# A change to a kernel

A Trainium2 kernel in raw Bass. Each change is traced through the code before it is run; then its result is given, and at the end why.

## The inputs

From the reference program:

~~~python
kernel_name = 'mk_conv_preact_d2_conv_nchw64_r2_6f18e0'
~~~

The reference program's inputs, by name, type and shape:

~~~text
x: float32 [8, 32, 80, 80]
L0_conv_w_off: float32 [18, 32, 3, 3]
L0_conv_b_off: float32 [18]
L0_conv_w_dcn: float32 [32, 32, 3, 3]
L0_conv_b_dcn: float32 [32]
L0_conv_gamma: float32 [32]
L0_conv_beta: float32 [32]
L0_conv_run_mean: float32 [32]
L0_conv_run_var: float32 [32]
L1_conv_w_om1: float32 [27, 32, 3, 3]
L1_conv_b_om1: float32 [27]
L1_conv_w_dcn1: float32 [32, 32, 3, 3]
L1_conv_bn1_g: float32 [32]
L1_conv_bn1_b: float32 [32]
L1_conv_bn1_m: float32 [32]
L1_conv_bn1_v: float32 [32]
L1_conv_w_om2: float32 [27, 32, 3, 3]
L1_conv_b_om2: float32 [27]
L1_conv_w_dcn2: float32 [32, 32, 3, 3]
L1_conv_bn2_g: float32 [32]
L1_conv_bn2_b: float32 [32]
L1_conv_bn2_m: float32 [32]
L1_conv_bn2_v: float32 [32]
~~~

## The kernel

This version passes the check below. Parts that the changes do not touch are left out, as marked.

~~~python
import numpy as np
import concourse.bass as bass
from concourse import mybir
from contextlib import ExitStack
from collections import namedtuple
B, C, H, W = 8, 32, 80, 80
HALVES, IMG = 2, 4
PAIRS = 4
P = IMG * C
R2 = 2 * C
TAPS, GROUPS, TPG = 9, 3, 3
PW = W + 2
LEAD = PW + 2
ITS, BT = 9, 6
# ... lines 15 to 22 left out
NT = W // TS
TILES = NT * NT
UNITS = 4
IDXS = UNITS * TAPS
XL = 26 * 256
DENSE = 26
SH = 5
RUN = SH * R2
# ... lines 31 to 33 left out
GBUF = 3
TAPB = 3
PREP = 13
# ... lines 37 to 39 left out
CHUNKS = 4
STRIPS, SROWS, SCOLS, SFIRST = 12, 4, 64, 16
WY = 10
# ... lines 43 to 49 stand in the diff
TAPW1 = WY1 * C
L0, C1, C2 = 0, 1, 2
NO = {L0: 18, C1: 27, C2: 27}
# ... lines 53 to 56 left out
Step = namedtuple("Step", "seg t q u v po i n prep before closes ahead wg drain built")
Round = namedtuple("Round", "g s k u v built pairs")
ALL = tuple(range(TILES))
REST = tuple(t for t in ALL if t // NT in (0, 4) or t % NT == 4)
GATHERED = [tuple(t for t in ALL if p not in C1_ROWS or t % NT == 4
                  or not C1_ROWS[p][0] <= t // NT * TS < C1_ROWS[p][1]) for p in range(PAIRS)]
HALF_STRIPS = [(C1_ROWS[p][1] - C1_ROWS[p][0]) // 2 if p in C1_ROWS else 0 for p in range(PAIRS)]
def build_program(nc, x, w_off, b_off, w_dcn, par, ident_d, base_y_d, base_x_d, bbase_d, out):
# ... lines 65 to 69 left out
    wtabs = [nc.dram_tensor(f"wtab{h}", (2 * WENT, R2), f32, kind="Internal") for h in range(HALVES)]
    tables = [nc.dram_tensor(f"table{g}", (2 * ENTRIES, R2), f32, kind="Internal").ap() for g in range(2 * PAIRS)]
    ctx = ExitStack()
    with ctx:
# ... lines 74 to 84 left out
        SUM = sb("SUM", [128, 2, TAPS, C])
# ... lines 86 to 101 left out
        OFFS = sb("OFFS", [128, 2, 128])
        SAMP = sb("SAMP", [TPG * C, 2, GROUPS, 128])
        T1 = sb("T1", [P, 2, 256])
        TB = [sb(f"TB{i}", [128, 2, BT * R2]) for i in range(NTB)]
        IDENT = sb("IDENT", [128, 128])
# ... lines 107 to 120 left out
        def spare(at, n, rows_=128):
            return PADS[1][0:rows_, 5120 + at:5120 + at + n]
        def lent(at, n, rows_=128):
# ... lines 124 to 127 left out
        XT1 = {p: lent(0, lent_at(p), W).rearrange("p (b y c) -> p b y c", b=2, c=C) for p in C1_ROWS}
        TX1F = {p: [lent(lent_at(p) + 1152 * i, 1152, W) for i in range(2)] for p in C1_ROWS}
        TX1 = {p: [t.rearrange("p (k n) -> p k n", k=TAPS) for t in TX1F[p]] for p in C1_ROWS}
        TY1 = {p: lent(lent_at(p) + 2304, IDXS * WY1).rearrange("p (n w) -> p n w", w=WY1) for p in C1_ROWS}
        shared = [lent(4992, WY1 * TPG * C), arena(5468, WY1 * TPG * C)]
        alone = [arena(2268 + i * WY1 * TPG * C, WY1 * TPG * C) for i in range(2)]
        PRODS1 = {p: [t.rearrange("p (w c) -> p w c", w=WY1) for t in (alone if p == PAIRS - 1 else shared)] for p in C1_ROWS}
# ... lines 135 to 138 left out
        NEGP1, ONE1, IOTA1 = CONST1[0:W, 0:1], CONST1[0:W, 1:2], CONST1[:, 2:2 + WY1]
# ... lines 140 to 144 left out
        OFFX = spare(1320, 256).rearrange("p (s n) -> p s n", s=2)
# ... lines 146 to 153 left out
        PXP = spare(1576, 256, 1)
        IOTA = sb("IOTA", [128, WY])[:, :]
        BOFFX = sb("BOFFX", [128, 1])
# ... lines 157 to 160 left out
        BOFF = [sb(f"BOFF{s}", [128, 1]) for s in (L0, C1, C2)]
        WDCN = sb("WDCN", [TPG * C, 3, GROUPS, C])
        PAR = sb("PAR", [P, NPAR])
        SCL = sb("SCL", [P, 3])
        SHF = sb("SHF", [P, 3])
# ... lines 166 to 168 left out
        GNS = sb("GNS", [P, HALVES])
        GNB = sb("GNB", [P, HALVES])
        GN2 = sb("GN2", [P, HALVES])
        BTP = [ps(f"BTP{i}", [128, 512]) for i in range(2)]
        OFFC = ps("OFFC", [128, 512])
        OFFT = ps("OFFT", [128, 512])
        RED = [ps(f"RED{i}", [128, 512]) for i in range(2)]
# ... lines 176 to 196 left out
        prod_used = sem("prod_used")
# ... lines 198 to 223 left out
        tx1_loaded = [sem(f"tx1_loaded{i}") for i in range(2)]
        tx1_abs = sem("tx1_abs")
        tx1_ready = sem("tx1_ready")
        taps1 = sem("taps1")
        weighted1 = sem("weighted1")
        xt1_psum = sem("xt1_psum")
        xt1_evac = [sem("xt1_evac_s"), sem("xt1_evac_v")]
# ... lines 231 to 237 left out
                self.mask_ready = sem(p + "mask_ready")
                self.prep_v = sem(p + "prep_v")
# ... lines 240 to 243 left out
                self.summed = sem(p + "summed")
                self.reduced = sem(p + "reduced")
                self.samp_ready = sem(p + "samp_ready")
                self.projected = sem(p + "projected")
                self.out_read = sem(p + "out_read")
# ... lines 249 to 251 left out
        main = Pipe("")
# ... lines 253 to 255 left out
        DSEG = [Seg(main, "d", L0, p, DENSE * p, p // 2, None, None, range(DENSE)) for p in range(PAIRS)]
        C1_TILES = sum(len(t) for t in GATHERED)
        GSEG = ([Seg(main, "g", C1, p, sum(len(t) for t in GATHERED[:p]), p // 2, (2, 0)[p // 2], p, GATHERED[p]) for p in range(PAIRS)]
                + [Seg(main, "g", C2, p, C1_TILES + len(REST) * p, (2, 0)[p // 2], None, PAIRS + p, REST) for p in range(PAIRS)])
# ... lines 260 to 263 left out
        HALF = sum(HALF_STRIPS)
        U_C2 = PAIRS * DENSE + C1_TILES + HALF
        V_C2 = UNITS * (PAIRS * DENSE + C1_TILES) + 2 * HALF
        WG_C2 = 12 * PAIRS * DENSE + 6 * HALF
        PREPS_C2 = PAIRS * DENSE + C1_TILES + HALF // 2 + 2
        def following(seg):
            if seg.kind == "c":
                return None
            line = DSEG if seg.kind == "d" else SSEG if seg.kind == "s" else GSEG if seg.z is main else FSEG[seg.p // 2]
            at = line.index(seg) + 1
            if at == len(line) or (seg.z is not main):
                return None
            return line[at]
# ... lines 277 to 290 left out
        def strip_row(seg, t):
            return (C1_ROWS[seg.p][0] if seg.kind == "c" else SFIRST) + SROWS * t
# ... lines 293 to 295 left out
        def column_groups(p):
            first, end = C1_ROWS[p]
            r0, r1 = first - 1 - BELOW1, end + 1 + WY1 - 1 - BELOW1
            return r0, [(r, min(8, r1 - r)) for r in range(r0, r1, 8)]
        def column_evacs(p, half):
            return sum((len(column_groups(j)[1]) + 1 - half) // 2 for j in C1_ROWS if j <= p)
# ... lines 302 to 316 left out
        def out_slot(seg, po):
            return OUT[0][:, po * 256:(po + 1) * 256] if seg.z is main and seg.s == C2 else OUT[po][:, 0:256]
# ... lines 319 to 324 left out
        def tile(seg, t):
            return seg.tiles[t] if isinstance(t, int) else t
        def loop(eng, on, count, slots, n0, u0, v0):
            z = slots[0].seg.z
            assert len(slots) % 2 == 0
# ... lines 330 to 373 stand in the diff
            return (seg.first + t) % 2
        def slots_of(kinds, gseg, at, dseg, at_d):
            res = []
# ... lines 377 to 384 left out
        KB = {("w", 0): 0, ("t", 0): 1, ("w", 1): 2}
# ... lines 386 to 393 left out
        def builds_of(on, c, its, kb, seg, windows):
            for i in its:
                on.build_step(kb, i, seg, windows, halves=c.half, upto=c.pairs)
            c.built += len(its)
        def schedule(eng, on):
# ... lines 399 to 422 left out
            for p in C1_ROWS:
                g, s = GSEG[p], CSEG[p]
                on.columns1(p, c.built, c.half)
                c.pairs = p
# ... lines 427 to 445 stand in the diff
            strips_and_tiles(on, c.n, c.u)
        def strips_and_tiles(on, n, u):
            on.calibrate(n)
            on.prepare(SSEG[0], 0, 0, n, 0)
            n += 1
            built = ITS * (KB["t", PAIRS] + 1)
            on.columns(0, built, 0)
            on.first_strip()
            for p in range(PAIRS):
                g, s = GSEG[PAIRS + p], SSEG[p]
                before = None
                for k in range(STRIPS):
# ... lines 458 to 462 left out
                    gprep = next_gathered(g, k, n)
                    n += gprep is not None
                    on.round_(now, before, sprep, gprep, k == STRIPS - 1)
                    before, u = now, u + 2
                    if p + 1 < PAIRS and k < ITS:
# ... lines 468 to 470 left out
                        built += 1
                if p + 1 < PAIRS:
                    on.columns(p + 1, built, s.first + STRIPS)
# ... lines 474 to 480 stand in the diff
            return (g.first + t - C1_TILES) % GBUF
        def next_gathered(seg, t, n):
            t += 2
# ... lines 484 to 501 left out
        def general_path(eng, on):
            k = 6
            on.restore()
            for h in range(HALVES):
                n = u = 0
                for i, seg in enumerate(FSEG[h]):
# ... lines 508 to 514 left out
                        on.finished(u, seg.z)
                    builds(on, range(ITS), KB_GENERAL + 6 * h + i, seg, False)
                    for q in range(2):
# ... lines 518 to 529 stand in the diff
            eng.wait_ge(flag_ready, 1)
            with eng.register("flag") as flag:
# ... lines 532 to 546 left out
        def _(sp):
# ... lines 548 to 617 left out
            def load_half(seg, t, im):
                h = seg.first + t
                sp.wait_ge(xo1_stored, 64 * (h // 2 + 1))
                if h:
                    sp.wait_ge(taps1, 18 * (h - 1) + 9 * (im + 1))
                src = bass.AP(xo1[h // 2 % 2], (t % 2 * 2 + im) * TAPS * 128, [[0, W], [1, TAPS * 128]])
                sp.dma_start(TX1F[seg.p][im], src).then_inc(tx1_loaded[im], 16)
            class on:
# ... lines 626 to 640 left out
                def consume_dense(step):
                    seg, t = step.seg, step.t
                    if t == DENSE - 1 and following(seg) is None:
                        return
# ... lines 645 to 656 stand in the diff
                    if seg is DSEG[0] and t == 0:
                        windows_ready(0)
# ... lines 659 to 680 left out
                def consume(step):
                    pass
# ... lines 683 to 756 left out
        def _(pe):
            class on:
# ... lines 759 to 811 left out
                def prepare(*prep):
                    on.convolve(*prep)
                    on.turn_offsets(*prep)
# ... lines 815 to 831 left out
                def turn_offsets(seg, t, q, n, md):
                    m_out = 2 * NO[seg.s]
                    pe.wait_ge(seg.z.off_evac, n + 1)
                    pe.sem_inc(pe_go, 1)
                    if paired(seg, t):
                        offs = OFFX[:, 0, :] if seg.kind == "s" else OFFS[:, int(seg.kind == "c"), :]
                        np_ = 64 + m_out
                        nc.tensor.transpose(OFFT[:, 0:np_], offs[0:np_, :], IDENT[0:np_, 0:np_]).then_inc(seg.z.off_tr, 1)
                        return
                    for tt in range(2):
                        last = nc.tensor.transpose(OFFT[:, tt * m_out:(tt + 1) * m_out], OFFS[0:m_out, tt, :], IDENT[0:m_out, 0:m_out])
                    last.then_inc(seg.z.off_tr, 1)
                def convolve_within(seg, t, q, n, md):
                    pe.wait_ge(seg.z.off_evac, n)
                    on.convolve_halves(seg, t, q, n, md)
# ... lines 847 to 876 left out
                def turn_within(seg, t, q, n, md, masks):
                    if masks is None:
                        pe.wait_ge(seg.z.prep_v, PREP * n)
                    elif seg.kind == "s":
                        pe.wait_ge(seg.z.mask_ready, masks)
# ... lines 882 to 887 stand in the diff
                    pe.wait_ge(z.samp_ready, step.v + 2 * tt + 1 + 3)
                    if tt == 0:
                        pe.wait_ge(z.out_read, step.u + 2 if z is main and seg.s == C2 else step.u + 1)
                    for gr in range(GROUPS):
                        for im in range(2):
                            at = seg.p % 2 * R2 + im * C
                            last = nc.tensor.matmul(out_slot(seg, step.po)[at:at + C, tt * 128:(tt + 1) * 128], WDCN[:, seg.s, gr, :],
                                                    SAMP[:, im, gr, :], start=(gr == 0), stop=(gr == GROUPS - 1))
                            if gr == GROUPS - 1:
                                last.then_inc(z.projected, 1)
                def consume(step):
# ... lines 899 to 914 left out
                def consume_dense(step):
                    z, prep = step.seg.z, step.prep
                    for b in range(UNITS):
                        pe.wait_ge(z.samp_ready, step.v + b + 1)
                        for gr in range(GROUPS):
# ... lines 920 to 924 left out
                            last.then_inc(prod_used, 1)
                            if b == 2 and gr == 1:
                                on.project_images(step, 0)
                        if prep and b == 0:
                            on.convolve(*prep)
# ... lines 930 to 975 stand in the diff
                    pe.wait_ge(main.out_read, U_C2 + 2)
                    pe.wait_ge(weighted1, 18 * HALF)
                    for e in tb_evac:
                        pe.wait_ge(e, ITS * (KB["t", PAIRS] + 1))
                    pe.wait_ge(strip_setup, 6)
                    nc.tensor.transpose(BTP[0][0:1, 0:128], CHK[:, 0:1], IDENT[:, :]).then_inc(strip_turned, 1)
                    nc.tensor.matmul(BTP[1][0:2 * 27, 0:1], ROWS[1], IDENT[0:1, 0:1], start=True, stop=True)
                    nc.tensor.matmul(BTP[1][64:64 + 2 * 27, 0:1], ROWS[1], IDENT[0:1, 0:1], start=True, stop=True).then_inc(strip_turned, 1)
# ... lines 984 to 1096 left out
        def _(act):
            class on:
                def norm(k, h, half, src, u=None, z=main):
# ... lines 1100 to 1106 left out
                    nc.scalar.activation(interior(ps_, h, 0, H // 2), src, ACT.Identity,
                                         bias=GNB[ps_, h:h + 1], scale=GNS[ps_, h:h + 1]).then_inc(normed_s, 1)
# ... lines 1109 to 1123 left out
                def columns1(p, built, halves):
                    if halves:
                        act.wait_ge(taps1, 18 * halves)
                    start = sum(len(column_groups(j)[1]) for j in C1_ROWS if j < p)
                    r0, groups = column_groups(p)
                    for j, (row, count) in list(enumerate(groups))[0::2]:
# ... lines 1130 to 1143 stand in the diff
                    on.mask(*prep)
                def take_offsets(seg, t, q, n, md):
                    if seg.kind == "d":
                        act.wait_ge(seg.z.off_tr, n + 1)
                        if past(n, 1):
                            act.wait_ge(seg.z.prep_v, PREP * n)
                        nc.scalar.activation(Q[:, :, :].rearrange("p (tt im k) two -> p tt im (k two)", tt=2, im=2),
                                             turned(seg, t), ACT.Copy).then_inc(seg.z.prep_v, 2)
                def offsets(seg, t, q, n, md):
# ... lines 1153 to 1159 left out
                    offs, bias = (OFFX[:, 0, :], BOFFX) if seg.kind == "s" else (OFFS[:, int(seg.kind == "c"), :], BOFF[seg.s])
# ... lines 1161 to 1168 left out
                def mask(seg, t, q, n, md):
                    if seg.kind == "d" or seg.s == L0:
                        return
                    if seg.kind == "g":
                        act.wait_ge(seg.z.prep_v, PREP * n + 2)
                    else:
                        act.wait_ge(seg.z.off_tr, n + 1)
                        act.wait_ge(seg.z.prep_v, PREP * n)
                    to = MASKS if seg.kind == "s" else MASK
                    done_ = {"g": seg.z.mask_ready, "c": mask1, "s": strip_mask}[seg.kind]
                    nc.scalar.activation(to[:, :, :].rearrange("p (tt im) k -> p tt im k", tt=2),
# ... lines 1180 to 1193 stand in the diff
                    elif s == C1:
                        nc.scalar.activation(pad_tile(seg, t), flat4(out_tile(seg, po)), ACT.Gelu,
                                             bias=SHF[ps_, s:s + 1], scale=SCL[ps_, s:s + 1]).then_inc(z.out_read, 1)
                    else:
                        act.wait_ge(z.tile_done, u + 1)
                        nc.scalar.activation(T1[ps_, po], out_tile(seg, po), ACT.Relu,
                                             bias=SHF[ps_, s:s + 1], scale=SCL[ps_, s:s + 1]).then_inc(z.out_read, 1)
# ... lines 1201 to 1269 left out
                def consume(step):
                    seg, t, u, po, prep = step.seg, step.t, step.u, step.po, step.prep
                    z, s, ps_, h = seg.z, seg.s, rows(seg.p), seg.p // 2
                    if s == C2:
                        act.wait_ge(z.tile_done, u + 1)
                        nc.scalar.activation(flat4(T1[ps_, po]), x_tile(seg, t), ACT.Identity,
                                             bias=GN2[ps_, h:h + 1], scale=GNS[ps_, h:h + 1]).then_inc(z.ident_ready, 1)
                    for b in range(UNITS):
                        act.wait_ge(z.reduced, UNITS * step.i + b + 1 + 2)
# ... lines 1279 to 1286 stand in the diff
                    else:
                        on.finish(step)
                    if prep:
                        on.mask(*prep)
                def consume_dense(step):
                    prep = step.prep
                    for b in range(UNITS):
                        act.wait_ge(prod_used, step.wg + 3 * b + 3 + GROUPS)
                        on.samples(step, b)
                        if prep and b == 0:
# ... lines 1297 to 1313 stand in the diff
                act.sem_inc(z.samp_ready, 2)
                act.sem_inc(z.out_read, 2)
            act.wait_ge(setup_v, 3)
# ... lines 1317 to 1320 left out
        def _(dve):
            done = [0]
# ... lines 1323 to 1330 left out
            class on:
# ... lines 1332 to 1419 left out
                    def after(k):
                        dve.wait_ge(prep_v, n0 + k)
# ... lines 1422 to 1465 left out
                def prepare(seg, t, q, n, md):
# ... lines 1467 to 1473 left out
                    if seg.kind == "s":
                        for part in range(3):
                            on.prepare_strip(part, seg, t, q, n, md)
                        return
# ... lines 1478 to 1483 stand in the diff
                    n0 = PREP * n
                    def after(k):
                        dve.wait_ge(prep_v, n0 + k)
# ... lines 1487 to 1491 left out
                    ty, tx = tile(seg, t) // NT, tile(seg, t) % NT
# ... lines 1493 to 1504 left out
                    after(6)
                    nc.vector.tensor_tensor(out=QF[:, :, :], in0=QF[:, :, :], in1=above[:, :, :], op=ALU.subtract).then_inc(prep_v, 1)
                    after(7)
# ... lines 1508 to 1513 stand in the diff
                    elif past(md, 2):
                        dve.wait_ge(z.summed, UNITS * (md - 1) + UNITS)
                    nc.vector.tensor_tensor(out=IDX[:, q, :].rearrange("p (s n) -> p s n", s=2),
# ... lines 1517 to 1521 left out
                def weigh(seg, t, q, n, md):
# ... lines 1523 to 1525 left out
                    def after(k):
                        dve.wait_ge(prep_v, PREP * n + k)
# ... lines 1528 to 1630 left out
                def scale(z, m, q, b):
                    dve.wait_ge(z.gathered[b], 16 * TAPS * (m + 1))
                    slots = G[:, b].rearrange("p k (s c) -> p (k s) c", s=CORNERS)
                    nc.vector.tensor_tensor(out=slots, in0=slots,
                                            in1=WEIGHTS[q][:, b * TAPS:(b + 1) * TAPS, :].rearrange("p k s -> p (k s)").unsqueeze(2).to_broadcast([128, TAPS * CORNERS, C]),
                                            op=ALU.mult).then_inc(z.scaled, 1)
                def halve(z, m, b):
                    g = G[:, b]
                    dve.wait_ge(z.scaled, UNITS * m + b + 1)
                    nc.vector.tensor_tensor(out=g[:, :, 0:2 * C], in0=g[:, :, 0:2 * C], in1=g[:, :, 2 * C:],
                                            op=ALU.add).then_inc(z.halved, 1)
                def sum_up(z, m, b):
                    g = G[:, b]
                    dve.wait_ge(z.halved, UNITS * m + b + 1)
                    dve.wait_ge(z.reduced, UNITS * m + b + 1)
                    nc.vector.tensor_tensor(out=SUM[:, b % 2], in0=g[:, :, 0:C], in1=g[:, :, C:2 * C],
                                            op=ALU.add).then_inc(z.summed, 1)
# ... lines 1648 to 1699 left out
                def consume(step):
                    seg, u, po, m = step.seg, step.u, step.po, step.i
                    z = seg.z
                    dve.wait_ge(z.prep_v, PREP * step.n)
                    for b in range(UNITS):
# ... lines 1705 to 1740 stand in the diff
                    if seg.s == C1:
                        dve.sem_inc(z.tile_done, 1)
                    elif seg.kind == "s":
                        x = x_strip(seg, t)
                        nc.vector.tensor_tensor(out=x, in0=x, in1=strip4(T1[ps_, po]), op=ALU.add).then_inc(z.tile_done, 1)
                    elif seg.kind == "d":
                        x = x_flat(seg, t)
                        nc.vector.tensor_tensor(out=x, in0=x, in1=T1[ps_, po], op=ALU.add).then_inc(z.tile_done, 1)
# ... lines 1749 to 1751 left out
                def consume_dense(step):
                    d, prep = step.i, step.prep
                    dve.wait_ge(main.prep_v, PREP * step.n)
                    for b in range(UNITS):
# ... lines 1756 to 1759 left out
                        for gr in range(GROUPS):
                            dve.wait_ge(prod_used, step.wg + (GROUPS if step.drain and b == 0 else 3 * b + gr + 1))
                            for j in range(TPG):
                                w9 = W9[:, step.q, b * TAPS + TPG * gr + j, :].rearrange("p (dy dx) -> p dy dx", dy=3)
                                last = nc.vector.tensor_tensor(
                                    out=PROD[gr][:, :, j * C:(j + 1) * C].rearrange("p (dy dx) c -> p dy dx c", dy=3),
                                    in0=win[:, gr:gr + 3, j:j + 3, :], in1=w9.unsqueeze(3).to_broadcast([128, 3, 3, C]), op=ALU.mult)
                            last.then_inc(prod, 1)
# ... lines 1768 to 1775 stand in the diff
                        on.finish(step.seg, step.t, step.u, step.po)
                def check(strips):
# ... lines 1778 to 1824 left out
        return nc.dram_tensor(name, v.shape, f32, kind="ExternalInput").ap()
# ... lines 1826 to 1846 left out
~~~

## The check

Each version is built for the chip and then run in the instruction-level simulator with its race detector on. The run must end, and the outputs must be finite and agree with the reference within bounds. A version can fail by a data race, a semaphore race, a deadlock, NaN or inf, wrong values, a read of memory that it has not written, or a refusal by the build. The simulator fills memory that was never written with NaN and refuses most reads of bytes that still belong to an earlier tile.

## Change 1, to the kernel above

~~~diff
--- before.py
+++ after.py
@@ -43,7 +43,7 @@
 TAPW = WY * C
 MARGIN, LOWEST, HIGHEST = 3.5, -14, 6
 MIXED = ("gd" * 4 + "gdd") * 2 + "gd"
-MIXED_C = ("gddgddgc" * 2) * 3 + "gdd"
+MIXED_C = "gddgdfd" * 4 + "gddgddfd" * 2
 WBUILD = range(0, 5), range(5, 9)
 C1_ROWS = {1: (32, 48), 2: (32, 48), 3: (32, 64)}
 WY1, BELOW1 = 15, 6
@@ -330,44 +330,52 @@
             for slot_ in slots:
                 assert slot_.t0 + 2 + slot_.dt * (count - 1) < len(slot_.seg.tiles)
             with eng.Fori(0, count) as j:
-                before = None
+                before = ()
                 for i, slot_ in enumerate(slots):
                     seg, t, k = slot_.seg, slot_.t0 + slot_.dt * j, len(slots) * j + i
                     n = n0 + k
                     u, v, po = u0 + k, v0 + UNITS * k, (u0 + i) % 2
                     prep = (seg, t + 2, slot_.q, n, seg.first + t + 2)
                     on.consume(Step(seg, t, slot_.q, u, v, po, seg.first + t, n, prep, before, i + 1 == len(slots), None, 0, False, 0))
-                    before = (seg, t, u, po)
+                    before = ((seg, t, u, po),)
             k = count * len(slots)
             return n0 + k, u0 + k, v0 + UNITS * k
-        def mix(on, c, kinds, gseg, at, dseg, at_d, cseg, at_c):
-            before = None
+        def mix(on, c, kinds, gseg, at, dseg, at_d, cseg, at_c, then=""):
+            before = ()
             for i, kind in enumerate(kinds):
-                seg = {"g": gseg, "d": dseg, "c": cseg}[kind]
-                t = {"g": at, "d": at_d, "c": at_c}[kind] + kinds[:i].count(kind)
-                prep = ahead = None
-                if kind == "c":
-                    if t % 2 and t + 1 < len(seg.tiles):
-                        prep = (seg, t // 2 + 1, 0, c.n, seg.first // 2 + t // 2 + 1)
+                seg = dseg if kind == "d" else gseg
+                done = sum(k == "d" if kind == "d" else k != "d" for k in kinds[:i])
+                t = done + (at_d if kind == "d" else at)
+                halves = at_c + kinds[:i + 1].count("f")
+                ahead = (cseg, halves) if (kinds + then)[i + 1:i + 2] == "f" else None
+                closes = i + 1 == len(kinds)
+                seg2, t2 = seg, t + 2
+                if t2 >= len(seg.tiles):
+                    seg2, t2 = following(seg), t2 - len(seg.tiles)
+                prep = seg2 and (seg2, t2, buffer_of(seg2, t2), c.n, seg2.first + t2)
+                step = Step(seg, t, buffer_of(seg, t), c.u, c.v, c.u % 2, seg.first + t, c.n, prep, before, closes,
+                            ahead, c.wg, c.drain, c.built)
+                before = ((seg, t, c.u, c.u % 2),)
+                c.n += prep is not None
+                if kind == "f":
+                    k = halves - 1
+                    prep = None
+                    if k % 2 and k + 1 < len(cseg.tiles):
+                        prep = (cseg, k // 2 + 1, 0, c.n, cseg.first // 2 + k // 2 + 1)
+                    half = Step(cseg, k, 0, c.u + 1, c.v, 1 - c.u % 2, cseg.first + k, c.n, prep, (), closes, None, c.wg, False, c.built)
+                    on.consume_both(step, half)
+                    before += ((cseg, k, c.u + 1, 1 - c.u % 2),)
+                    c.n += prep is not None
+                    c.half += 1
+                elif kind == "d":
+                    on.consume_dense(step)
                 else:
-                    seg2, t2 = seg, t + 2
-                    if t2 >= len(seg.tiles):
-                        seg2, t2 = following(seg), t2 - len(seg.tiles)
-                    prep = seg2 and (seg2, t2, buffer_of(seg2, t2), c.n, seg2.first + t2)
-                if kinds[i + 1:i + 2] == "c":
-                    ahead = (cseg, at_c + kinds[:i].count("c"))
-                step = Step(seg, t, buffer_of(seg, t), c.u, c.v, c.u % 2, seg.first + t, c.n, prep, before, i + 1 == len(kinds),
-                            ahead, c.wg, c.drain, c.built)
-                {"g": on.consume, "d": on.consume_dense, "c": on.consume_half}[kind](step)
-                before = (seg, t, c.u, c.u % 2)
-                c.n += prep is not None
-                c.u += 1
-                c.v += 2 if kind == "c" else UNITS
+                    on.consume(step)
+                c.u += 2 if kind == "f" else 1
+                c.v += 6 if kind == "f" else UNITS
                 if kind != "g":
-                    c.wg += 6 if kind == "c" else 12
-                    c.drain = kind == "c"
-                if kind == "c":
-                    c.half += 1
+                    c.wg += 6 if kind == "f" else 12
+                    c.drain = kind == "f"
         def buffer_of(seg, t):
             if seg.tiles is REST:
                 return slot(seg, t)
@@ -427,19 +435,21 @@
                 on.prepare(s, 0, 0, c.n, s.first // 2)
                 c.n += 1
                 if p < PAIRS - 1:
-                    mix(on, c, MIXED_C, g, 0, DSEG[p + 1], 0, s, 0)
+                    mix(on, c, MIXED_C, g, 0, DSEG[p + 1], 0, s, 0, "f")
                     if p == 2:
                         on.dense_done(c.u)
                     on.norm(3 + p, (p + 1) // 2, (p + 1) % 2, None, c.u)
-                    for k in range(2):
-                        mix(on, c, "gc", g, 19 + k, None, 0, s, 6 + k)
-                        builds_of(on, c, WBUILD[k], KB["t", p + 1], GSEG[p + 1], False)
+                    mix(on, c, "f", g, 18, None, 0, s, 6, "f")
+                    builds_of(on, c, WBUILD[0], KB["t", p + 1], GSEG[p + 1], False)
+                    mix(on, c, "f", g, 19, None, 0, s, 7)
+                    builds_of(on, c, WBUILD[1], KB["t", p + 1], GSEG[p + 1], False)
+                    mix(on, c, "g", g, 20, None, 0, s, 8)
                 else:
                     on.finished(ENDS[0])
-                    for k in range(3):
-                        mix(on, c, "gcgc", g, 2 * k, None, 0, s, 2 * k)
+                    for k, kinds in enumerate(("gf", "ff", "ff")):
+                        mix(on, c, kinds, g, 2 * k, None, 0, s, max(0, 2 * k - 1), "f")
                         builds_of(on, c, range(3 * k, 3 * k + 3), KB["t", PAIRS], GSEG[PAIRS], False)
-                    mix(on, c, "gc" * 10 + "g", g, 6, None, 0, s, 6)
+                    mix(on, c, "f" * 11, g, 6, None, 0, s, 5)
                 ENDS[p] = c.u
             on.unlend(c.half)
             assert (c.n, c.u, c.v, c.wg, c.half) == (PREPS_C2, U_C2, V_C2, WG_C2, HALF)
@@ -474,7 +484,7 @@
                 else:
                     on.check(s.first + STRIPS)
                 gprep = next_gathered(g, STRIPS, n)
-                on.consume(Step(g, STRIPS, slot(g, STRIPS), u, V_C2 + UNITS * (u - U_C2), u % 2, g.first + STRIPS, n, gprep, None, True, None, 0, False, 0))
+                on.consume(Step(g, STRIPS, slot(g, STRIPS), u, V_C2 + UNITS * (u - U_C2), u % 2, g.first + STRIPS, n, gprep, (), True, None, 0, False, 0))
                 n, u = n + (gprep is not None), u + 1
             on.pair_done(PAIRS - 1)
         def slot(g, t):
@@ -518,12 +528,12 @@
                         on.prepare(seg, q, (seg.first + q) % 2, n + q, seg.first + q)
                     n += 2
                     n, u, v = loop(eng, on, 11, slots_of("gg", seg, 0, None, 0), n, u, UNITS * u)
-                    before = None
+                    before = ()
                     for t in range(22, TILES):
                         q = (seg.first + t) % 2
                         prep = (seg, t + 2, q, n, seg.first + t + 2) if t + 2 < TILES else None
                         on.consume(Step(seg, t, q, u, UNITS * u, u % 2, seg.first + t, n, prep, before, t + 1 == TILES, None, 0, False, 0))
-                        before = (seg, t, u, u % 2)
+                        before = ((seg, t, u, u % 2),)
                         n, u = n + (prep is not None), u + 1
                     on.ended(seg, u)
         def if_past_reach(eng, work):
@@ -645,12 +655,12 @@
                     if t == DENSE - 1 and seg is DSEG[1]:
                         windows_ready(1)
                     next_windows(seg, t)
-                def consume_half(step):
-                    if step.prep:
-                        on.prepare(*step.prep)
-                    if step.t + 1 < len(step.seg.tiles):
+                def consume_both(step, half):
+                    if half.prep:
+                        on.prepare(*half.prep)
+                    if half.t + 1 < len(half.seg.tiles):
                         for im in range(2):
-                            load_half(step.seg, step.t + 1, im)
+                            load_half(half.seg, half.t + 1, im)
                 def calibrate(n):
                     pass
                 def prepare(seg, t, q, n, md):
@@ -882,6 +892,10 @@
                     else:
                         pe.wait_ge(seg.z.prep_v, PREP * (n - 1) + 1)
                     on.turn_offsets(seg, t, q, n, md)
+                def turn_after_tile(seg, t, q, n, md, tile_prep):
+                    pe.wait_ge(main.prep_v, PREP * (n - 1) + 2)
+                    pe.wait_ge(main.mask_ready, tile_prep[4] + 1)
+                    on.turn_offsets(seg, t, q, n, md)
                 def project_images(step, tt):
                     seg = step.seg
                     z = seg.z
@@ -930,46 +944,86 @@
                         if prep and b == 1:
                             on.turn_offsets(*prep)
                     on.project_images(step, 1)
-                def reduce_half(step, im, gr):
+                def taps_half(half, im, gr):
+                    seg, t, p, h = half.seg, half.t, half.seg.p, half.i
+                    r0, _ = column_groups(p)
                     if gr == 0:
-                        pe.wait_ge(main.samp_ready, step.v + im + 1)
-                    at = 6 * step.i + 3 * im + gr
+                        pe.wait_ge(tx1_ready, 2 * h + im + 1)
+                    for j in range(TPG):
+                        k = TPG * gr + j
+                        c = 18 * h + 9 * im + k
+                        if c > 1:
+                            pe.wait_ge(weighted1, c - 1)
+                        row = strip_row(seg, t // 2) + t % 2 * 2 + k // 3 - 1 - BELOW1 - r0
+                        nc.tensor.matmul(BTP[c % 2][:, 0:TAPW1], TX1[p][im][:, k, :],
+                                         XT1[p][:, im, row:row + WY1, :].rearrange("p w c -> p (w c)"),
+                                         start=True, stop=True).then_inc(taps1, 1)
+                def reduce_half(half, im, gr):
+                    if gr == 0:
+                        pe.wait_ge(main.samp_ready, half.v + (2, 4)[im])
+                    at = 6 * half.i + 3 * im + gr
                     pe.wait_ge(weighted1, 3 * (at + 1))
                     for w in range(WY1):
-                        last = nc.tensor.matmul(RED[im][0:TPG * C, gr * 128:(gr + 1) * 128],
-                                                PRODS1[step.seg.p][at % 2][:, w, :], IDENT[:, :],
+                        last = nc.tensor.matmul(RED[1][0:TPG * C, gr * 128:(gr + 1) * 128],
+                                                PRODS1[half.seg.p][at % 2][:, w, :], IDENT[:, :],
                                                 start=(w == 0), stop=(w == WY1 - 1), is_transpose=True)
                     last.then_inc(prod_used, 1)
-                def consume_half(step):
-                    seg, t, prep = step.seg, step.t, step.prep
-                    p, h = seg.p, step.i
-                    r0, _ = column_groups(p)
+                def turn_unit(step, b):
+                    pe.wait_ge(main.summed, UNITS * step.i + b + 1 + UNITS)
+                    pe.wait_ge(main.samp_ready, step.v + (1, 3, 5, 6)[b])
+                    for gr in range(GROUPS):
+                        last = nc.tensor.transpose(RED[0][0:TPG * C, gr * 128:(gr + 1) * 128],
+                                                   SUM[:, b % 2, TPG * gr:TPG * (gr + 1), :].rearrange("p k c -> p (k c)"),
+                                                   IDENT[:, :])
+                    last.then_inc(main.reduced, 1)
+                def project_units(step, units, sampled):
+                    pe.wait_ge(main.samp_ready, step.v + sampled)
+                    for b, x, po, _ in units:
+                        if b == 0:
+                            pe.wait_ge(main.out_read, step.u + 1 + x)
+                    for gr in range(GROUPS):
+                        for b, x, po, tt in units:
+                            at = step.seg.p % 2 * R2 + b % 2 * C
+                            last = nc.tensor.matmul(out_slot(step.seg, po)[at:at + C, tt * 128:(tt + 1) * 128], WDCN[:, C1, gr, :],
+                                                    SAMP[:, x, gr, :], start=(gr == 0), stop=(gr == GROUPS - 1))
+                            if gr == GROUPS - 1:
+                                last.then_inc(main.projected, 1)
+                def consume_both(step, half):
                     for e in tb_evac:
                         pe.wait_ge(e, step.built)
-                    for half, e in enumerate(xt1_evac):
-                        pe.wait_ge(e, column_evacs(p, half))
-                    for im in range(2):
-                        pe.wait_ge(tx1_ready, 2 * h + im + 1)
-                        for gr in range(GROUPS):
-                            for j in range(TPG):
-                                k = TPG * gr + j
-                                c = 18 * h + 9 * im + k
-                                if c > 1:
-                                    pe.wait_ge(weighted1, c - 1)
-                                row = strip_row(seg, t // 2) + t % 2 * 2 + k // 3 - 1 - BELOW1 - r0
-                                nc.tensor.matmul(BTP[c % 2][:, 0:TAPW1], TX1[p][im][:, k, :],
-                                                 XT1[p][:, im, row:row + WY1, :].rearrange("p w c -> p (w c)"),
-                                                 start=True, stop=True).then_inc(taps1, 1)
-                            if gr:
-                                on.reduce_half(step, im, gr - 1)
-                            elif im:
-                                on.reduce_half(step, 0, GROUPS - 1)
-                        if prep and im == 0:
-                            on.convolve(*prep)
-                    on.reduce_half(step, 1, GROUPS - 1)
-                    if prep:
-                        on.turn_offsets(*prep)
-                    on.project_images(step, 0)
+                    for side, e in enumerate(xt1_evac):
+                        pe.wait_ge(e, column_evacs(half.seg.p, side))
+                    tiles = [(b, 0, step.po, b // 2) for b in range(UNITS)]
+                    halves = [(im, 1, half.po, 0) for im in range(2)]
+                    on.taps_half(half, 0, 0)
+                    if step.prep:
+                        on.convolve(*step.prep)
+                    on.taps_half(half, 0, 1)
+                    on.reduce_half(half, 0, 0)
+                    if step.prep:
+                        on.turn_offsets(*step.prep)
+                    on.taps_half(half, 0, 2)
+                    on.turn_unit(step, 0)
+                    on.reduce_half(half, 0, 1)
+                    on.taps_half(half, 1, 0)
+                    on.reduce_half(half, 0, 2)
+                    on.project_units(step, tiles[0:1], 3)
+                    on.turn_unit(step, 1)
+                    on.taps_half(half, 1, 1)
+                    on.reduce_half(half, 1, 0)
+                    on.project_units(step, [tiles[1], halves[0]], 5)
+                    if half.prep:
+                        on.convolve_within(*half.prep)
+                    on.taps_half(half, 1, 2)
+                    on.turn_unit(step, 2)
+                    on.reduce_half(half, 1, 1)
+                    on.project_units(step, tiles[2:3], 6)
+                    on.turn_unit(step, 3)
+                    on.reduce_half(half, 1, 2)
+                    if half.prep:
+                        on.turn_after_tile(*half.prep, step.prep)
+                    on.project_units(step, tiles[3:4], 7)
+                    on.project_units(step, halves[1:2], 8)
                 def dense_done(u):
                     pass
                 def calibrate(n):
@@ -1130,14 +1184,12 @@
                         act.wait_ge(xt1_psum, start + j + 1)
                         nc.scalar.activation(XT1[p][:, :, row - r0:row - r0 + count, :],
                                              BTP[0][0:W, 0:count * R2].rearrange("p (y b c) -> p b y c", y=count, b=2), ACT.Copy).then_inc(xt1_evac[0], 1)
-                def tents1(seg, t):
-                    h = seg.first + t
-                    for im in range(2):
-                        tx = TX1F[seg.p][im]
-                        act.wait_ge(tx1_loaded[im], 16 * (h + 1))
-                        nc.scalar.activation(tx, tx, ACT.Abs, bias=NEGP1).then_inc(tx1_abs, 1)
-                        act.wait_ge(tx1_abs, 2 * h + im + 1)
-                        nc.scalar.activation(tx, tx, ACT.Relu, bias=ONE1, scale=-1.0).then_inc(tx1_ready, 1)
+                def tents1(seg, t, im):
+                    h, tx = seg.first + t, TX1F[seg.p][im]
+                    act.wait_ge(tx1_loaded[im], 16 * (h + 1))
+                    nc.scalar.activation(tx, tx, ACT.Abs, bias=NEGP1).then_inc(tx1_abs, 1)
+                    act.wait_ge(tx1_abs, 2 * h + im + 1)
+                    nc.scalar.activation(tx, tx, ACT.Relu, bias=ONE1, scale=-1.0).then_inc(tx1_ready, 1)
                 def prepare(*prep):
                     on.offsets(*prep)
                     on.take_offsets(*prep)
@@ -1180,14 +1232,18 @@
                                          turned(seg, t)[:, :, :, 18:27], ACT.Sigmoid).then_inc(done_, 1)
                 def samples(step, b):
                     on.samples_unit(step.seg.z, step.v + b, b % 2)
+                def sample(projected, x):
+                    act.wait_ge(main.projected, projected)
+                    nc.scalar.activation(SAMP[:, x], RED[x][0:TPG * C, 0:GROUPS * 128].rearrange("p (g n) -> p g n", g=GROUPS),
+                                         ACT.Copy).then_inc(main.samp_ready, 1)
                 def samples_unit(z, v, x):
                     act.wait_ge(z.projected, v + 1)
                     nc.scalar.activation(SAMP[:, x], RED[x][0:TPG * C, 0:GROUPS * 128].rearrange("p (g n) -> p g n", g=GROUPS),
                                          ACT.Copy).then_inc(z.samp_ready, 1)
-                def finish(step):
+                def finish(step, projected=None):
                     seg, t, u, po = step.seg, step.t, step.u, step.po
                     z, s, ps_ = seg.z, seg.s, rows(seg.p)
-                    act.wait_ge(z.projected, step.v + (2 if seg.kind == "c" else UNITS) + 2)
+                    act.wait_ge(z.projected, step.v + UNITS + 2 if projected is None else step.v + projected)
                     if seg.kind == "c":
                         nc.scalar.activation(half_out(seg, t), strip4(out_tile(seg, po)[:, 0:128]), ACT.Gelu,
                                              bias=SHF[ps_, s:s + 1], scale=SCL[ps_, s:s + 1]).then_inc(z.out_read, 1)
@@ -1279,8 +1335,8 @@
                         on.samples(step, b)
                         if prep and b == 2:
                             on.offsets(*prep)
-                        if step.ahead and b == 1:
-                            on.tents1(*step.ahead)
+                        if step.ahead and b > 1:
+                            on.tents1(*step.ahead, b - 2)
                     if s == C2:
                         act.wait_ge(z.pre_gelu, c2_count(seg, t, u) + 1)
                         nc.scalar.activation(T1[ps_, po], T1[ps_, po], ACT.Gelu).then_inc(z.out_read, 1)
@@ -1297,17 +1353,36 @@
                             on.offsets(*prep)
                         if prep and b == 1:
                             on.take_offsets(*prep)
+                        if step.ahead and b > 1:
+                            on.tents1(*step.ahead, b - 2)
                     on.finish(step)
-                def consume_half(step):
-                    prep = step.prep
-                    for im in range(2):
+                def consume_both(step, half):
+                    def tile_sample(b):
+                        act.wait_ge(main.reduced, UNITS * step.i + b + 1 + 2)
+                        on.sample(step.v + (1, 3, 4, 6)[b], 0)
+                    def half_sample(im):
                         act.wait_ge(prod_used, step.wg + 3 * im + 3 + GROUPS)
-                        on.samples(step, im)
-                        if prep and im == 0:
-                            on.offsets(*prep)
-                    if prep:
-                        on.mask(*prep)
-                    on.finish(step)
+                        on.sample(step.v + (2, 5)[im], 1)
+                    if step.prep:
+                        on.offsets(*step.prep)
+                    tile_sample(0)
+                    if step.prep:
+                        on.mask(*step.prep)
+                    half_sample(0)
+                    tile_sample(1)
+                    if step.ahead:
+                        on.tents1(*step.ahead, 0)
+                    if half.prep:
+                        on.offsets(*half.prep)
+                    tile_sample(2)
+                    tile_sample(3)
+                    half_sample(1)
+                    if half.prep:
+                        on.mask(*half.prep)
+                    on.finish(step, 7)
+                    on.finish(half, 8)
+                    if step.ahead:
+                        on.tents1(*step.ahead, 1)
                 def check(strips):
                     pass
             for z in pipes:
@@ -1478,6 +1553,9 @@
                     on.place(seg, t, q, n, md)
                     on.weigh(seg, t, q, n, md)
                 def place(seg, t, q, n, md):
+                    on.locate(seg, t, q, n, md)
+                    on.index(seg, t, q, n, md)
+                def locate(seg, t, q, n, md):
                     z, s = seg.z, seg.s
                     sides, above = (SIDES_C2, GT_C2) if seg.tiles is REST else (SIDES, GT)
                     prep_v = z.prep_v
@@ -1508,6 +1586,10 @@
                     nc.vector.scalar_tensor_tensor(out=FLAT[:, :], in0=QF[:, :, 0], scalar=float(PW), in1=QF[:, :, 1],
                                                    op0=ALU.mult, op1=ALU.add).then_inc(prep_v, 1)
                     nc.vector.tensor_tensor(out=sides[:, :, :, 1], in0=Q[:, :, :], in1=QF[:, :, :], op=ALU.subtract).then_inc(prep_v, 1)
+                def index(seg, t, q, n, md):
+                    z, prep_v = seg.z, seg.z.prep_v
+                    def after(k):
+                        dve.wait_ge(prep_v, PREP * n + k)
                     after(8)
                     if seg.tiles is REST and md >= C1_TILES + 2:
                         dve.wait_ge(z.summed, UNITS * (md - 1))
@@ -1705,36 +1787,59 @@
                         on.scale(z, m, step.q, b)
                         on.halve(z, m, b)
                         on.sum_up(z, m, b)
-                        if step.before and b == 1:
-                            on.finish(*step.before)
+                        if b == 1:
+                            for tile_ in step.before:
+                                on.finish(*tile_)
                     if seg.s == C2:
                         on.add_residual(seg, u, po, step.v + UNITS - 1)
                     if step.prep:
                         on.prepare(*step.prep)
                     if step.closes:
                         on.finish(seg, step.t, u, po)
-                def consume_half(step):
-                    seg, h = step.seg, step.i
+                def weight_half(half, im, k):
+                    gr, j, p = k // TPG, k % TPG, half.seg.p
+                    at, c = 3 * im + gr, 18 * half.i + 9 * im + k
+                    if j == 0:
+                        dve.wait_ge(prod_used, half.wg + GROUPS + max(0, at - 1))
+                    dve.wait_ge(taps1, c + 1)
+                    nc.vector.tensor_tensor(
+                        out=PRODS1[p][(6 * half.i + at) % 2][:, :, j * C:(j + 1) * C],
+                        in0=BTP[c % 2][:, 0:TAPW1].rearrange("p (w c) -> p w c", w=WY1),
+                        in1=TY1[p][:, (half.t % 2 * 2 + im) * TAPS + k, :].unsqueeze(2).to_broadcast([128, WY1, C]),
+                        op=ALU.mult).then_inc(weighted1, 1)
+                def consume_both(step, half):
+                    m, q = step.i, step.q
                     dve.wait_ge(main.prep_v, PREP * step.n)
                     for im in range(2):
-                        for gr in range(GROUPS):
-                            at = 3 * im + gr
-                            dve.wait_ge(prod_used, step.wg + GROUPS + max(0, at - 1))
-                            for j in range(TPG):
-                                k = TPG * gr + j
-                                c = 18 * h + 9 * im + k
-                                dve.wait_ge(taps1, c + 1)
-                                nc.vector.tensor_tensor(
-                                    out=PRODS1[seg.p][(6 * h + at) % 2][:, :, j * C:(j + 1) * C],
-                                    in0=BTP[c % 2][:, 0:TAPW1].rearrange("p (w c) -> p w c", w=WY1),
-                                    in1=TY1[seg.p][:, (step.t % 2 * 2 + im) * TAPS + k, :].unsqueeze(2).to_broadcast([128, WY1, C]),
-                                    op=ALU.mult).then_inc(weighted1, 1)
-                        if step.before and im == 0:
-                            on.finish(*step.before)
+                        b = 2 * im
+                        on.weight_half(half, im, 0)
+                        on.scale(main, m, q, b)
+                        on.weight_half(half, im, 1)
+                        on.halve(main, m, b)
+                        on.weight_half(half, im, 2)
+                        on.weight_half(half, im, 3)
+                        on.sum_up(main, m, b)
+                        on.weight_half(half, im, 4)
+                        on.scale(main, m, q, b + 1)
+                        on.weight_half(half, im, 5)
+                        if im == 0:
+                            for tile_ in step.before:
+                                on.finish(*tile_)
+                        on.weight_half(half, im, 6)
+                        on.halve(main, m, b + 1)
+                        on.weight_half(half, im, 7)
+                        on.sum_up(main, m, b + 1)
+                        on.weight_half(half, im, 8)
+                        if im == 0 and step.prep:
+                            on.locate(*step.prep)
                     if step.prep:
-                        on.prepare(*step.prep)
+                        on.index(*step.prep)
+                        on.weigh(*step.prep)
+                    if half.prep:
+                        on.prepare(*half.prep)
                     if step.closes:
-                        on.finish(seg, step.t, step.u, step.po)
+                        for now in (step, half):
+                            on.finish(now.seg, now.t, now.u, now.po)
                 def finish(seg, t, u, po):
                     z, ps_ = seg.z, rows(seg.p)
                     dve.wait_ge(z.out_read, u + 1 + 2)
@@ -1768,8 +1873,9 @@
                             k = GROUPS * b + gr - TENTS_AT
                             if prep and 0 <= k < TENTS - 1:
                                 on.tents(k, *prep)
-                        if step.before and b == 0:
-                            on.finish(*step.before)
+                        if b == 0:
+                            for tile_ in step.before:
+                                on.finish(*tile_)
                     if prep:
                         on.tents(TENTS - 1, *prep)
                     if step.closes:
~~~

### Trace

1. Hunks in order.
 - `MIXED_C` and `mix`: kind "c" is replaced by "f", a gathered tile plus a half strip in one `consume_both`. This touches c.n, c.u (+2), c.v (+6), c.wg (+6), `ahead`, and `before`, which becomes a tuple.
 - Schedule: tails become "f", "f", "g" for p=1,2 and "gf", "ff", "ff", "f"*11 for p=3. Outside `mix`, `Step` calls pass `()` or a one-element tuple.
 - SP: `consume_both` prepares `half.prep`, then loads the next half.
 - PE: `turn_after_tile`, `taps_half`, `turn_unit`, `project_units` and an interleaved order. Tiles use RED[0] and SAMP[0], halves RED[1] and SAMP[1].
 - ACT: `tents1` is split per image; adds `sample`, `finish(projected)` and a new order in `consume_both`.
 - DVE: `place` splits into `locate` and `index`; `weight_half`, interleaved scale/halve/sum, `before` loops.

2. Counts. "gddgdfd"*4 gives g8 d16 f4 and "gddgddfd"*2 gives g4 d10 f2, so 18 gathered tiles, 26 dense and 6 halves. Then come f (tile 18, half 6), f (tile 19, half 7) and g (tile 20), that is 21 tiles and 8 halves. If TS is 16 (its line is left out; NT must be 5 for `REST` to make sense), GATHERED for rows 32–48 is 25−4 = 21. For p=3, "gf", "ff", "ff" take tiles 0–5 and halves 0–4, and "f"*11 takes tiles 6–16 and halves 5–15: 17 tiles and 16 halves, matching 25−8 and (64−32)/2. The totals agree.

3. Is RED or SAMP reused too early? The ACT line `act.sem_inc(z.samp_ready, 2)` shows a seed of 2, so samp_ready = v+2 on entry. ACT samples in the order T0, H0, T1, T2, T3, H1. `turn_unit` waits v+(1,3,5,6), which is the previous RED[0] sample, then T0, T1 and T2. `reduce_half` waits v+2 (all earlier) and v+4 (H0). PE projects T0, T1, H0, T2, T3, H1. With the same offset of 2 (as in `step.v + UNITS + 2`), `tile_sample` waits v+(1,3,4,6), which is the previous SAMP[0] user, then T0, T1, T2. `half_sample` waits v+2 and v+5, all earlier and then H0. The projection waits 3, 5, 6, 7, 8 name exactly samples 1, 3, 4, 5, 6. `pe.wait_ge(main.samp_ready, step.v + sampled)` closes this.

4. Do the OUT banks clash? The tile takes OUT[u%2] and the half OUT[1−u%2]. The first matmuls wait out_read u+1 and u+2, seeded by 2, so units u−2 and u−1 have been read. `on.finish(step, 7)` needs five projections, T0 to T3 included; `finish(half, 8)` needs all six. PE writing H1 while ACT reads the tile touches the other bank, which the Trainium skill's PSUM page allows. T1 and H0 interleave in different banks, so neither `start` clears the other's bits.

5. BTP and PRODS1. Tap c waits weighted1 ≥ c−1, so the reader of c−2 is done with that bank. `weight_half` waits prod_used wg+3+max(0, at−1), so reduction at−2 is done. For im=0, k=8 needs weighted1 7 beyond its base; DVE k=6 needs `reduce_half(0,0)`, which PE issues before `taps_half(half, 0, 2)`. That chain makes progress.

6. OFFT when f follows f: could `turn_offsets(step.prep)` overwrite offsets DVE still reads for the previous half prep? PE issues it after `reduce_half(half, 0, 0)`, which waits for three products of the current step. DVE is a strict FIFO, and those products come behind the previous step's `on.prepare(*half.prep)`. Ordered.

7. ACT mask of `step.prep` sits before `half_sample(0)` and waits prep_v PREP·n+2, produced in DVE `locate` after im=0, k=8. DVE reaches it without needing H0: k=6 needs reduction 0 and sum_up(1) needs only older `reduced` counts. No cycle there.

8. Now `ahead` and the loads. In p=3, k=1 of the tail loop runs "ff" with at_c=1. First f: halves = 1+1 = 2, so its own half is k=1, and since the next kind is "f", `ahead = (cseg, 2)`. Also `if k % 2 and k + 1 < len(cseg.tiles)` holds (1 is odd, 2 < 16), so `half.prep` is strip `k // 2 + 1` = 1. Halves 2 and 3 belong to strip 1, whose offsets are produced by this very `half.prep`. Were they prepared earlier? The printed schedule prepares only `on.prepare(s, 0, 0, c.n, s.first // 2)`, strip 0. The count agrees: 3 initial plus 3+3+7 is 16 = HALF//2, one prep per strip.

9. What does `tents1(*ahead, 0)` wait for? CSEG[3].first is 8+8 = 16, so h = 18 and it waits tx1_loaded[0] ≥ 16·19. SP issues that load in `load_half(half.seg, half.t + 1, im)` of this step, behind its own `on.prepare(*half.prep)`, and with `sp.wait_ge(xo1_stored, 64 * (h // 2 + 1))` = 640, ten strips. Strips 0 to 8 have been stored so far; the tenth is index 9, this step's `half.prep` (first//2 + 1 = 9).

10. Who lets strip 9 be stored? The store lines are left out; likely DVE must run `on.prepare(*half.prep)` on transposed offsets. They come from PE `turn_after_tile`, whose `turn_offsets` waits off_evac n+1. The evacuation is ACT `on.offsets(*half.prep)`. In ACT's `consume_both` the order is `tile_sample(1)`, then `if step.ahead: on.tents1(*step.ahead, 0)`, then `if half.prep: on.offsets(*half.prep)`. ACT's instruction stream runs in program order, so offsets stands behind the wait for its own result. The likely cycle is ACT tents → SP load → xo1 store → DVE prepare → PE turn → ACT offsets.

11. Could another path break the cycle? DVE also cannot reach its prepare: it sits after `index`/`weigh` and the im=1 taps, with PE stalled at T2's projection because ACT's `tile_sample(2)` is behind the same wait. The old order had a plain g between two c's, so its tents ran in a later step than the prep. For p=1,2 the odd halves 1, 3 and 5 are followed by "d", so `ahead` is None in those steps; half 6 looks ahead to 7 in the same strip; half 7 has no `ahead`. Half 0 of p=3 looks ahead to half 1, again the same strip. So the first meeting is half 1 of p=3.

12. Remaining: loop and general-path tuples match the DVE `for tile_ in step.before` loops. The Pool engine's code is left out, so whether it walks `mix` cannot be seen. The SP store lines are left out too, but the load count and the ACT order decide.

13. Forecast: the semaphore arithmetic for RED, SAMP, OUT and BTP holds, and no earlier race shows. At p=3, half 1, ACT waits for tents of a strip whose offsets it has yet to evacuate, on every schedule. The run is expected to stop there in a deadlock.

Verdict before the run: it deadlocks (chance of passing: 6 in 100).

### Result

The version deadlocked.

~~~text
DeadlockException: Deadlock detected!
simulate(): machine quiescent with 19 timeline(s) still parked — deadlock:
  Core 0: ACT waits for SP, SP waits for ACT.
  The program has branches, so an instruction said to be still to come may never run.
  Core 0: ACT is stuck at I-76000 (Activation, kernel.py:1190): tx1_loaded0 (Sem155) is 288 and must be >= 304. SP I-852 (DMACopy, kernel.py:634) would add 16, but comes 5 instructions after I-846, where SP is stuck; 13 more instructions would add to it.
  Core 0: SP is stuck at I-846 (DMACopy, kernel.py:678): off_evac (Sem167) is 185 and must be >= 186. ACT I-76006 (Activation, kernel.py:1219) would add 1, but comes 4 instructions after I-76000, where ACT is stuck; 118 more instructions would add to it.
  Core 0: DVE is stuck at I-94088 (EventSemaphore, just before kernel.py:1501): mask1 (Sem153) is 9 and must be >= 10. ACT I-76018 (Activation, kernel.py:1231) would add 1, but comes 12 instructions after I-76000, where ACT is stuck; 6 more instructions would ad
~~~

## Trying a fix

Steps 8 to 10 found it. ACT waits for `tx1_loaded0` at 304 = 16·19, half 18, and holds 288; SP waits for `off_evac` 186, which ACT adds four instructions later. DVE's `mask1` wait for 10 is the same missing strip; its line is cut. Both tents must follow that evacuation.

~~~diff
--- before.py
+++ after.py
@@ -1371,6 +1371,4 @@
                     half_sample(0)
                     tile_sample(1)
-                    if step.ahead:
-                        on.tents1(*step.ahead, 0)
                     if half.prep:
                         on.offsets(*half.prep)
@@ -1383,4 +1381,5 @@
                     on.finish(half, 8)
                     if step.ahead:
+                        on.tents1(*step.ahead, 0)
                         on.tents1(*step.ahead, 1)
                 def check(strips):
~~~

ACT now issues the offsets, mask, samples and both finishes before either image's tents, so SP, PE and DVE can complete the strip that the load needs. Counts and the order of the two images stay the same, and PE reads the tents only in the next step behind `tx1_ready`. The remaining risk is a race or wrong value in the interleaved code that the deadlock hid, mainly in left-out preparation lines. Chance of passing: 83 in 100.

The patched version passed the check.

The run confirms that the deadlock is gone and that no fault hidden behind it shows in the check; the patched version was not run on a chip. The patch cures the fault and keeps the fused step. It gives up the place of the first image's tents between ACT's samples, also in steps without `half.prep`, and placing them behind both finishes is more order than the cycle asks for.

## Why change 1 failed

The rule comes from the code and the message: an engine's stream runs in order, so a wait must not stand ahead of the instruction that its own fulfilment needs. Before the change the gathered tile between two halves put the tents one step behind the strip's preparation.

A chip would hang too (not run): the Trainium skill's page on debugging hangs lists unsatisfiable semaphore waits as a cause, and this one depends on no timing.

The trace in hindsight. The forecast of a deadlock was right, and steps 8 and 9 and the ACT order in step 10 decided it.

Step 10 draws a longer cycle than the one reported: "ACT tents → SP load → xo1 store → DVE prepare → PE turn → ACT offsets". SP itself is parked on the evacuation that ACT has yet to issue, before it reaches the load, so ACT and SP alone close a cycle. SP's prepare lines are left out, so the part of the chain through the store rests on a likely reading.

Step 11 is false in "DVE also cannot reach its prepare". PE issues `taps_half(half, 1, 2)` and `reduce_half(half, 1, 1)` before the projection that waits for v+6, so DVE can finish its products. The message parks it on `mask1`, the counter kept for kind "c".

To carry over. When a change merges two pipeline steps into one, check on each engine's in-order stream whether a wait for the next item's load now stands ahead of the instruction that produces that load's source; test the trip where look-ahead and preparation concern the same strip.
